# A change to a kernel

A Trainium2 kernel in raw Bass. Each change is traced through the code before it is run; then its result is given, and at the end why.

## The inputs

From the reference program:

~~~python
kernel_name = 'mk_dlrm_tower_d1_rec_r8_ae8b43'
~~~

The reference program's inputs, by name, type and shape:

~~~text
dense_ctx: float32 [512, 16]
ids: int32 [512, 39]
tbl_0: float32 [12500, 16]
tbl_1: float32 [12500, 16]
tbl_2: float32 [1000, 16]
tbl_3: float32 [1250, 16]
tbl_4: float32 [1250, 16]
tbl_5: float32 [1000, 16]
tbl_6: float32 [1250, 16]
tbl_7: float32 [125000, 16]
tbl_8: float32 [125000, 16]
tbl_9: float32 [1000, 16]
tbl_10: float32 [125000, 16]
tbl_11: float32 [125000, 16]
tbl_12: float32 [1250, 16]
tbl_13: float32 [125000, 16]
tbl_14: float32 [1250, 16]
tbl_15: float32 [1000, 16]
tbl_16: float32 [1250, 16]
tbl_17: float32 [12500, 16]
tbl_18: float32 [1000, 16]
tbl_19: float32 [12500, 16]
tbl_20: float32 [125000, 16]
tbl_21: float32 [1250, 16]
tbl_22: float32 [1250, 16]
tbl_23: float32 [12500, 16]
tbl_24: float32 [1000, 16]
tbl_25: float32 [1000, 16]
tbl_26: float32 [12500, 16]
tbl_27: float32 [1250, 16]
tbl_28: float32 [12500, 16]
tbl_29: float32 [125000, 16]
tbl_30: float32 [125000, 16]
tbl_31: float32 [12500, 16]
tbl_32: float32 [125000, 16]
tbl_33: float32 [125000, 16]
tbl_34: float32 [1250, 16]
tbl_35: float32 [12500, 16]
tbl_36: float32 [12500, 16]
tbl_37: float32 [1250, 16]
tbl_38: float32 [1000, 16]
W_top1: float32 [400, 512]
b_top1: float32 [512]
W_top2: float32 [512, 256]
b_top2: float32 [256]
W_top3: float32 [256, 1]
L0_rec_W0: float32 [128, 1521]
L0_rec_b0: float32 [128]
L0_rec_W1: float32 [128, 4992]
L0_rec_b1: float32 [128]
L0_rec_W2: float32 [128, 4992]
L0_rec_b2: float32 [128]
~~~

## The kernel

This version passes the check below. Parts that the changes do not touch are left out, as marked.

~~~python
from contextlib import ExitStack
import numpy as np
import concourse.bass as bass
from concourse import mybir
F32 = mybir.dt.float32
F32R = mybir.dt.float32r
I32 = mybir.dt.int32
ALU = mybir.AluOpType
ACT = mybir.ActivationFunctionType
AX_X = mybir.AxisListType.X
VOCABS = [12500, 12500, 1000, 1250, 1250, 1000, 1250, 125000, 125000, 1000, 125000, 125000, 1250,
          125000, 1250, 1000, 1250, 12500, 1000, 12500, 125000, 1250, 1250, 12500, 1000, 1000, 12500,
          1250, 12500, 125000, 125000, 12500, 125000, 125000, 1250, 12500, 12500, 1250, 1000]
B, FIELDS, D, H = 512, 39, 16, 128
CTX = 16
N1, N2 = 512, 256
COLS = B * D
CW = 512
CHUNKS = COLS // CW
CB = CW // D
HALF_CHUNKS = CHUNKS // 2
# ... lines 22 to 29 stand in the diff
QT = -(-SHIFTS // SPT)
QT_LAST = (SPT - 1) * FIELDS
X_ROWS = FIELDS + SPT * QT - 1
DUP = X_ROWS - FIELDS
# ... lines 34 to 57 stand in the diff
    return range(g * GF, min(FIELDS, (g + 1) * GF))
D_FIELDS = [j for g in D_GROUPS for j in fields_of(g)]
D_ENDS = [sum(len(fields_of(g)) for g in D_GROUPS[:d + 1]) for d in range(ND)]
# ... lines 61 to 67 stand in the diff
    with ExitStack() as stack:
        def sb(name, shape, dt=F32):
            return stack.enter_context(nc.sbuf_tensor(name, shape, dt))
        def ps(name):
            return stack.enter_context(nc.psum_tensor(name, [128, 512], F32))
        def sem(name):
            return stack.enter_context(nc.semaphore(name))
# ... lines 75 to 79 left out
        w0_sb = sb("w0_sb", [PK, QT, H])
# ... lines 81 to 83 left out
        bias_sb = sb("bias_sb", [128, 3])
        bias0d = sb("bias0d", [128, 1])
        bias2d = sb("bias2d", [128, 1])
        b1_rows = sb("b1_rows", [128, H])
        no_bias = sb("no_bias", [128, H])
        bt1_sb = sb("bt1_sb", [128, N1 // 128])
        bt2_sb = sb("bt2_sb", [128, N2 // 128])
        wt3_sb = sb("wt3_sb", [128, N2 // 128])
# ... lines 92 to 108 stand in the diff
        z = sb("z", [128, 3, B])
        w1_sb = g_sb[:, :, 0:H]
        w0b_sb = g_sb[0:PK, 0:QT, H:2 * H]
        h1 = products[:, 0:N1 // 128, :]
        h2 = products[:, N1 // 128:N1 // 128 + N2 // 128, :]
        y_sb = products[0:1, N1 // 128 + N2 // 128, :]
# ... lines 115 to 122 stand in the diff
        rows_picked = sem("rows_picked")
        gathered = [[sem(f"gathered_{half}{buf}") for buf in range(BUFS)] for half in ("first", "second")]
        written = [sem("written_first"), sem("written_second")]
        w0_loaded, late_loaded, small_loaded = sem("w0_loaded"), sem("late_loaded"), sem("small_loaded")
        w1_loaded = [sem(f"w1_loaded{part}") for part in range(3)]
# ... lines 128 to 134 stand in the diff
        transposed, xt_ready = sem("transposed"), sem("xt_ready")
        diag_copied = [sem("diag_copied_first"), sem("diag_copied_second")]
# ... lines 137 to 143 stand in the diff
        mlp_ready, mlp_stored = sem("mlp_ready"), sem("mlp_stored")
        mlp_loaded = sem("mlp_loaded")
        out_written = sem("out_written")
        block = stack.enter_context(nc.Block())
        def gathers_until(m):
            return 16 * HALF_G * (1 if isinstance(m, int) and m < BUFS else m - (BUFS - 2))
        @block.gpsimd
        def _(pool):
            def pick_rows(m, buf):
                ids_now = ids_sb[:, bass.ds(m, 1), :].rearrange("p a g -> p (a g)")
                nc.gpsimd.tensor_tensor(rows_now[:, buf, :], ids_now, bases_sb[:, :], ALU.add
                                        ).then_inc(rows_picked, 1)
                pool.wait_ge(rows_picked, m + 1)
                nc.gpsimd.tensor_tensor(passed[:, :], bases_sb[:, 0:1], bases_sb[:, 0:1], ALU.add)
            def gather(buf, g):
                parts = 128 if g < GATHERS - 1 else LAST_G
                nc.gpsimd.indirect_dma_start(
# ... lines 161 to 178 stand in the diff
                                pool.wait_ge(written[half], 32 * (n + 3))
                                if half == 0:
                                    pool.wait_ge(gathered[1][BUFS - 1], gathers_until(n + 2))
                                    pick_rows(n + 3, BUFS - 1)
                                else:
                                    nc.gpsimd.tensor_tensor(passed[:, :], bases_sb[:, 0:1], bases_sb[:, 0:1],
                                                            ALU.add)
                            gather(BUFS - 1, step)
# ... lines 187 to 197 left out
        def _(sp):
            def value(count):
                return count if isinstance(count, int) else sp.snap(sp.to_reg(count))
            def write_x(m, half, buf):
                there = value(gathers_until(m))
                sp.wait_ge(gathered[half][buf], there)
                def write(row, g0, g1, parts):
                    dst = bass.AP(x_rows.tensor, m * XC + row * CW, [[D, parts], [FPG * CW, g1 - g0], [1, D]])
                    sp.dma_start(dst, emb[0:parts, buf, g0:g1, :]).then_inc(written[half], 16)
                if half == 0:
                    write(0, 0, HALF_G, 128)
                    write(FIELDS, 0, HALF_G, 128)
# ... lines 210 to 241 stand in the diff
            sp.dma_start(ident[:, :], ident_in).then_inc(small_loaded, 16)
            sp.dma_start(mask[:, :], mask_in).then_inc(small_loaded, 16)
# ... lines 244 to 288 stand in the diff
            sp.wait_ge(mlp_stored, N1 // 128 + N2 // 128 + 1)
            sp.dma_start(out, y_sb[:, :]).then_inc(out_written, 16)
# ... lines 291 to 369 stand in the diff
            nc.vector.memset(diag[:, :, :, :], 0.0).then_inc(diag_zeroed, 1)
            dve.wait_ge(small_loaded, 64)
            nc.vector.tensor_scalar(bias0d[:, :], bias_sb[:, 0:1], float(D), None, ALU.mult)
            nc.vector.tensor_scalar(bias2d[:, :], bias_sb[:, 2:3], float(D), None, ALU.mult
                                    ).then_inc(bias_ready, 1)
            for part in range(3):
                j0, j1 = FIELDS * part // 3, FIELDS * (part + 1) // 3
                dve.wait_ge(w1_hi_ready, part + 1)
# ... lines 378 to 419 stand in the diff
                    bank, filled = d_ps[d % D_RING], d_filled
                    if d >= D_RING:
                        pe.wait_ge(vector_added, NDF * q + D_ENDS[d - D_RING])
                    elif not is_zero(q):
# ... lines 424 to 446 stand in the diff
                base = 0 if c0 < HALF_CHUNKS else HB
                pe.wait_ge(g_stored, BLKS * c1)
                if part == 0:
                    pe.wait_ge(late_loaded, 16 * (3 + HALF_CHUNKS))
                else:
                    pe.wait_ge(z3_stored, part)
                for j in range(FIELDS):
                    mm = nc.tensor.matmul(z3_ps[:, 0:(c1 - c0) * CB], w2_sb[:, j, :],
# ... lines 455 to 478 stand in the diff
            pe.wait_ge(w0_ready, 1)
            for t in range(QT):
# ... lines 481 to 495 stand in the diff
            pe.wait_ge(staged_ready, NA * (last_q + 1))
            def mlp1(mt, rows):
                cols = slice(128 * mt, 128 * (mt + 1))
                return nc.tensor.matmul(banks[mt][:, :], wt1_sb[:, rows, cols], z[:, rows, :],
                                        start=False, stop=(rows == 2))
            for mt in range(N1 // 128):
# ... lines 502 to 509 stand in the diff
                mlp1(mt, 1)
            pe.wait_ge(z3_stored, 3)
            for mt in range(N1 // 128):
                mlp1(mt, 2).then_inc(mlp_ready, 1)
            for mt in range(N2 // 128):
                for kt in range(N1 // 128):
                    if mt == 0:
                        pe.wait_ge(mlp_stored, kt + 1)
                    mm = nc.tensor.matmul(a_ps[1 + mt][:, :], wt2_sb[:, kt, 128 * mt:128 * (mt + 1)], h1[:, kt, :],
                                          start=(kt == 0), stop=(kt == N1 // 128 - 1))
                mm.then_inc(mlp_ready, 1)
            for kt in range(N2 // 128):
                pe.wait_ge(mlp_stored, N1 // 128 + kt + 1)
                mm = nc.tensor.matmul(g_ps[0:1, :], wt3_sb[:, kt:kt + 1], h2[:, kt, :],
                                      start=(kt == 0), stop=(kt == N2 // 128 - 1))
# ... lines 525 to 573 stand in the diff
            def store_z3(part):
                cols = slice(PARTS[part][0] * CB, PARTS[part][1] * CB)
# ... lines 576 to 601 stand in the diff
                j0, j1 = FIELDS * part // 3, FIELDS * (part + 1) // 3
                nc.scalar.dma_start(w1_sb[:, j0:j1, :], w1[:, j0:j1, :]).then_inc(w1_loaded[part], 16)
            act.wait_ge(small_loaded, 64)
            act.wait_ge(diag_zeroed, 1)
            for i in range(BLKS):
                last = nc.scalar.copy(diag[:, i, :, FIELDS], mask[:, :])
            last.then_inc(diag_set, 1)
            for part in range(3):
                j0, j1 = FIELDS * part // 3, FIELDS * (part + 1) // 3
                act.wait_ge(w1_loaded[part], 16)
                nc.scalar.copy(w1_hi[:, j0:j1, :], w1_sb[:, j0:j1, :]).then_inc(w1_hi_ready, 1)
            store_xt(0, 0)
# ... lines 614 to 628 stand in the diff
                act.wait_ge(mlp_ready, mt + 1)
                nc.scalar.activation(h1[:, mt, :], banks[mt][:, :], ACT.Relu, bias=bt1_sb[:, mt:mt + 1]
                                     ).then_inc(mlp_stored, 1)
            for mt in range(N2 // 128):
                act.wait_ge(mlp_ready, N1 // 128 + mt + 1)
                nc.scalar.activation(h2[:, mt, :], a_ps[1 + mt][:, :], ACT.Relu, bias=bt2_sb[:, mt:mt + 1]
                                     ).then_inc(mlp_stored, 1)
            act.wait_ge(mlp_ready, N1 // 128 + N2 // 128 + 1)
            nc.scalar.copy(y_sb[:, :], g_ps[0:1, :]).then_inc(mlp_stored, 1)
def kernel(**inputs):
    import concourse.bacc as bacc
    from concourse.bass_utils import run_bass_kernel_spmd
# ... lines 641 to 644 left out
    first = np.zeros(GATHERS * FPG, np.int32)
# ... lines 646 to 672 left out
    aps = {n.removesuffix("_dram"): nc.dram_tensor(n, v.shape, mybir.dt.from_np(v.dtype), kind="ExternalInput").ap()
           for n, v in arrays.items()}
    aps["x_rows"] = nc.dram_tensor("x_rows", (CHUNKS, XC), F32, kind="Internal").ap()
    aps["out"] = nc.dram_tensor("out_dram", (1, B), F32, kind="ExternalOutput").ap()
# ... lines 677 to 679 left out
~~~

## The check

Each version is built for the chip and then run in the instruction-level simulator with its race detector on. The run must end, and the outputs must be finite and agree with the reference within bounds. A version can fail by a data race, a semaphore race, a deadlock, NaN or inf, wrong values, a read of memory that it has not written, or a refusal by the build. The simulator fills memory that was never written with NaN and refuses most reads of bytes that still belong to an earlier tile.

## Change 1, to the kernel above

~~~diff
--- before.py
+++ after.py
@@ -22,8 +22,6 @@
 HB = B // 2
 BLK_B = 128 // D
 BLKS = CW // 128
-PAIRS = BLKS // 2
-PW = 2 * 128
 SHIFTS = FIELDS // 2 + 1
 SPT = 128 // FIELDS
 PK = SPT * FIELDS
@@ -34,24 +32,34 @@
 XC = X_ROWS * CW
 GF = 512 // H
 GROUPS = -(-FIELDS // GF)
-D_GROUPS = (1, 4, 7, 9)
-A_GROUPS = (0, 2, 3, 5, 6, 8)
+D_GROUPS = (1, 4, 6, 9)
+A_GROUPS = (0, 2, 3, 5, 7, 8)
 ND, NA = len(D_GROUPS), len(A_GROUPS)
-D_RING, A_RING = 2, 3
-ADDS = NA - 2
+D_RING, A_RING = 2, 4
+ADDS = 4
+KEEP = NA - ADDS
+PARTS_LEFT = 2 + KEEP * GF
 PARTS = [(0, HALF_CHUNKS), (HALF_CHUNKS, CHUNKS - 4), (CHUNKS - 4, CHUNKS)]
+PART_AT = {HALF_CHUNKS: 0, CHUNKS - 1: 1}
 FPG = 128 // CB
 GATHERS = -(-FIELDS // FPG)
 HALF_G = GATHERS // 2
 LAST_G = CB * (FIELDS - FPG * (GATHERS - 1))
 BUFS = 3
-L0_AT = {(1, 1): 0, (1, 4): 1, (1, 7): 2, (2, 1): 3, (2, 5): 4, (2, 8): 5, (3, 1): 6}
-TRANSPOSE_AT = (2, 3)
-G_AT = {2: 0, 6: 1}
-PRODUCTS_AT = {(1, 1): [0], (1, 2): [1], (1, 3): [2], (2, 1): [3], (2, 3): [4], (3, 0): [5], (3, 3): [6]}
-FIRST_PRODUCTS_AT = {(0, 2): [0], (0, 3): [1], (1, 0): [2], (1, 1): [3], (1, 2): [4], (1, 3): [5], (2, 1): [6]}
-SECOND_PRODUCTS_AT = {(3, 1): [0, 1], (3, 2): [2, 3], (3, 3): [4, 5, 6]}
-GATHER_AT = {(0, 2): 0, (0, 4): 1, (1, 2): 2, (1, 4): 3, (1, 3): 4, (2, 2): 5, (2, 4): 6, (3, 2): 7, (3, 3): 8, (3, 4): 9}
+L0_AT = {(1, 0): 0, (1, 3): 1, (1, 6): 2, (1, 9): 3, (2, 2): 4, (2, 5): 5, (2, 8): 6}
+LATE_L0_AT = {(1, 8): 0, (2, 0): 1, (2, 2): 2, (2, 4): 3, (2, 6): 4, (2, 8): 5, (3, 2): 6}
+TRANSPOSE_AT, FIRST_TRANSPOSE_AT = (0, 5), (1, 5)
+STORE_XT_AT, FIRST_STORE_XT_AT = (0, 4), (1, 4)
+LAYER2_AT, STORE_Z3_AT = (1, 2), (1, 1)
+G_AT, STORE_G_AT = 7, 5
+REDUCE_AT = 1
+HIGH_X1_AT, LOW_X1_AT, SUM_X1_AT = (3, 3), (3, 2), (0, 0)
+NEXT_PRODUCTS_AT = {(2, 2): 0, (2, 3): 1, (3, 0): 2, (3, 3): 3}
+PRODUCTS_AT = {(0, 2): 4, (0, 3): 5, (1, 0): 6}
+FIRST_PRODUCTS_AT = {(1, 0): 0, (1, 2): 1, (1, 3): 2, (2, 0): 3, (2, 2): 4, (2, 3): 5, (3, 0): 6}
+SECOND_PRODUCTS_AT = {(0, 0): 0, (0, 2): 1, (0, 3): 2, (1, 0): 3, (1, 2): 4, (1, 3): 5, (2, 0): 6}
+FIRST_TILES = 4
+GATHER_AT = {(0, 1): 0, (0, 3): 1, (1, 1): 2, (1, 2): 3, (1, 3): 4, (2, 1): 5, (2, 3): 6, (3, 1): 7, (3, 2): 8, (3, 3): 9}
 W2_STEP = FIELDS // HALF_CHUNKS + 1
 W2_FIRST = FIELDS - W2_STEP * (HALF_CHUNKS - 1)
 def fields_of(g):
@@ -61,7 +69,7 @@
 NDF = len(D_FIELDS)
 def is_zero(count):
     return isinstance(count, int) and count == 0
-assert ND % D_RING == 0 and NA % A_RING == 0 and sorted(D_GROUPS + A_GROUPS) == list(range(GROUPS))
+assert ND % D_RING == 0 and NA * BLKS % A_RING == 0 and sorted(D_GROUPS + A_GROUPS) == list(range(GROUPS))
 assert all(len(fields_of(g)) == GF for g in A_GROUPS) and DUP == FPG * HALF_G and W2_FIRST > 0
 def build(nc, ids, bases, tables, x_rows, w0a, w0b, w1, w2, biases, b1_row, ctx_in, wt1, wt1c, bt1, wt2, bt2, wt3,
           ident_in, mask_in, out):
@@ -92,17 +100,13 @@
         ident = sb("ident", [128, 128])
         mask = sb("mask", [128, BLK_B])
         shifted = sb("shifted", [128, QT, CW])
-        rows3 = sb("rows3", [PK, CW])
+        rows3 = sb("rows3", [PK, 2, CW])
         products = sb("products", [128, QT, CW])
-        x1_hi = sb("x1_hi", [128, CW], F32R)
-        x1_lo = sb("x1_lo", [128, CW], F32R)
+        x1_hi = sb("x1_hi", [128, 2, CW], F32R)
+        x1_lo = sb("x1_lo", [128, 2, CW], F32R)
         xrow = sb("xrow", [FIELDS, CW])
-        xt = sb("xt", [128, BLKS, FIELDS])
-        staged = sb("staged", [128, ADDS, GF, H])
-        staged_last = sb("staged_last", [128, PAIRS, 2, GF, H])
-        sums = sb("sums", [128, PAIRS, 2, GF, H])
-        acc = sb("acc", [128, PAIRS, 2, 2, H])
-        fold = sb("fold", [128, 2, 2, H])
+        xt = sb("xt", [128, 2, BLKS, FIELDS])
+        parts = sb("parts", [128, 2, 2 + NA * GF, H])
         x2t = sb("x2t", [128, 2, H])
         diag = sb("diag", [128, BLKS, BLK_B, FIELDS + 1])
         g_sb = sb("g_sb", [128, FIELDS, HB])
@@ -115,8 +119,8 @@
         wt1_sb = shifted[:, 0:3, :]
         wt2_sb = shifted[:, 3:5, :].rearrange("p a (t n) -> p (a t) n", n=N2)
         wt1c_sb, ctx_sb = shifted[0:CTX, 5, :], shifted[0:CTX, 6, :]
-        quad_ps, misc_ps, g_ps = ps("quad_ps"), ps("misc_ps"), ps("g_ps")
-        xt_ps, z3_ps = misc_ps[:, 0:BLKS * FIELDS], misc_ps[:, 256:512]
+        quad_ps, g_ps = ps("quad_ps"), ps("g_ps")
+        xt_ps, z3_ps = quad_ps[:, 0:BLKS * FIELDS], quad_ps[:, 256:512]
         d_ps = [ps(f"d_ps{r}") for r in range(D_RING)]
         a_ps = [ps(f"a_ps{r}") for r in range(A_RING)]
         ids_loaded = sem("ids_loaded")
@@ -128,7 +132,8 @@
         w0_ready, bias_ready = sem("w0_ready"), sem("bias_ready")
         w1_hi_ready, w1_lo_ready = sem("w1_hi_ready"), sem("w1_lo_ready")
         diag_zeroed, diag_set = sem("diag_zeroed"), sem("diag_set")
-        x_loaded, xrow_loaded = sem("x_loaded"), sem("xrow_loaded")
+        x_loaded = [sem("x_loaded_first"), sem("x_loaded_second")]
+        xrow_loaded = sem("xrow_loaded")
         products_ready, products_used = sem("products_ready"), sem("products_used")
         x1_hi_ready, x1_lo_ready = sem("x1_hi_ready"), sem("x1_lo_ready")
         z1_summed, z1_biased = sem("z1_summed"), sem("z1_biased")
@@ -137,7 +142,6 @@
         d_filled, a_filled = sem("d_filled"), sem("a_filled")
         vector_added, pool_added = sem("vector_added"), sem("pool_added")
         staged_ready = sem("staged_ready")
-        last_added, folded, acc_added = sem("last_added"), sem("folded"), sem("acc_added")
         x2t_ready = sem("x2t_ready")
         g_ready, g_stored = sem("g_ready"), sem("g_stored")
         z3_ready, z3_stored = sem("z3_ready"), sem("z3_stored")
@@ -161,18 +165,19 @@
                     out=emb[0:parts, buf, g, :], out_offset=None, in_=tables[:, :],
                     in_offset=bass.IndirectOffsetOnAxis(ap=rows_now[0:parts, buf, g:g + 1], axis=0),
                 ).then_inc(gathered[g // HALF_G][buf], 16)
-            def add(n, i, a):
+            def add(n, i, k):
                 q = BLKS * n + i
-                pool.wait_ge(staged_ready, NA * q + a + 1)
-                if a > 1:
-                    pool.wait_ge(pool_added, ADDS * q + a - 1)
-                now = sums[:, i // 2, i % 2, :, :]
-                nc.gpsimd.tensor_tensor(now, now, staged[:, a - 1, :, :], ALU.add).then_inc(pool_added, 1)
+                pool.wait_ge(staged_ready, NA * q + KEEP + k + 1)
+                if k >= KEEP:
+                    pool.wait_ge(pool_added, ADDS * q + k - KEEP + 1)
+                now, more = 2 + GF * (k % KEEP), 2 + GF * (KEEP + k)
+                nc.gpsimd.tensor_tensor(parts[:, i % 2, now:now + GF, :], parts[:, i % 2, now:now + GF, :],
+                                        parts[:, i % 2, more:more + GF, :], ALU.add).then_inc(pool_added, 1)
             def body(n, gathering=True):
                 for i in range(BLKS):
-                    for a in range(1, ADDS + 1):
-                        add(n, i, a)
-                        step = GATHER_AT.get((i, a))
+                    for k in range(ADDS):
+                        add(n, i, k)
+                        step = GATHER_AT.get((i, k))
                         if gathering and step is not None:
                             if step in (0, HALF_G):
                                 half = step // HALF_G
@@ -210,32 +215,41 @@
                 else:
                     write(FPG * HALF_G, HALF_G, GATHERS - 1, 128)
                     write(FPG * (GATHERS - 1), GATHERS - 1, GATHERS, LAST_G)
-            def load_x(m):
-                all_written, multiplied = value(32 * (m + 1)), value(QT * m)
+            def load_x(m, u):
+                all_written = value(32 * (m + 1))
+                first_multiplied, multiplied = value(QT * m - QT + FIRST_TILES), value(QT * m)
                 sp.wait_ge(written[0], all_written)
                 sp.wait_ge(written[1], all_written)
                 if not is_zero(m):
-                    sp.wait_ge(products_ready, multiplied)
-                for s in reversed(range(SPT)):
-                    rows = slice(FIELDS * s, FIELDS * (s + 1))
-                    src = bass.AP(x_rows.tensor, m * XC + s * QT * CW, [[CW, FIELDS], [CW, QT], [1, CW]])
-                    sp.dma_start(shifted[rows, :, :], src).then_inc(x_loaded, 16)
-                    src = bass.AP(x_rows.tensor, m * XC, [[CW, FIELDS], [1, CW]])
-                    sp.dma_start(rows3[rows, :], src).then_inc(x_loaded, 16)
+                    sp.wait_ge(products_ready, first_multiplied)
+                halves = ((0, FIRST_TILES), (FIRST_TILES, QT))
+                for half, (t0, t1) in enumerate(halves):
+                    if half == 1 and not is_zero(m):
+                        sp.wait_ge(products_ready, multiplied)
+                    for s in reversed(range(SPT)):
+                        rows = slice(FIELDS * s, FIELDS * (s + 1))
+                        src = bass.AP(x_rows.tensor, m * XC + (s * QT + t0) * CW, [[CW, FIELDS], [CW, t1 - t0], [1, CW]])
+                        sp.dma_start(shifted[rows, t0:t1, :], src).then_inc(x_loaded[half], 16)
+                        if half == 0:
+                            src = bass.AP(x_rows.tensor, m * XC, [[CW, FIELDS], [1, CW]])
+                            sp.dma_start(rows3[rows, u, :], src).then_inc(x_loaded[half], 16)
             def load_xrow(m):
+                all_written, before = value(32 * (m + 1)), value(m)
+                sp.wait_ge(written[0], all_written)
+                sp.wait_ge(written[1], all_written)
                 if not is_zero(m):
-                    sp.wait_ge(transposed, m)
+                    sp.wait_ge(transposed, before)
                 src = bass.AP(x_rows.tensor, m * XC, [[CW, FIELDS], [1, CW]])
                 sp.dma_start(xrow[:, :], src).then_inc(xrow_loaded, 16)
-            def copy_diag(P, pair):
-                transposed_now, taken_before = value(P + 1), value(2 * (P - 1))
+            def copy_diag(n, u, pair):
+                transposed_now, taken_before = value(n + 1), value(BLKS * (n - 1) + 2 * pair + 2)
                 sp.wait_ge(xt_ready, transposed_now)
-                if not (isinstance(P, int) and P < 2):
+                if not is_zero(n):
                     sp.wait_ge(g_ready, taken_before)
                 blks = slice(2 * pair, 2 * pair + 2)
                 for b in range(BLK_B):
                     rows = slice(D * b, D * (b + 1))
-                    sp.dma_start(diag[rows, blks, b, 0:FIELDS], xt[rows, blks, :]).then_inc(diag_copied[pair], 16)
+                    sp.dma_start(diag[rows, blks, b, 0:FIELDS], xt[rows, u, blks, :]).then_inc(diag_copied[pair], 16)
             sp.dma_start(ids_sb[:, :, :], ids).then_inc(ids_loaded, 16)
             sp.dma_start(bases_sb[:, :], bases).then_inc(ids_loaded, 16)
             sp.dma_start(bias_sb[:, :], biases).then_inc(small_loaded, 16)
@@ -244,45 +258,46 @@
             sp.dma_start(b1_rows[:, :], b1_row.to_broadcast([128, H])).then_inc(small_loaded, 16)
             write_x(0, 0, 0)
             write_x(0, 1, 0)
-            load_x(0)
             load_xrow(0)
+            load_x(0, 0)
             write_x(1, 0, 1)
             write_x(1, 1, 1)
-            load_x(1)
+            load_xrow(1)
+            load_x(1, 1)
             sp.wait_ge(diag_set, 1)
-            copy_diag(0, 0)
+            copy_diag(0, 0, 0)
             write_x(2, 0, 2)
-            def body(n, loading=True, writing=True, last=False):
+            def body(n, u, loading=True, writing=True, last=False):
                 if loading:
                     write_x(n + 2, 1, 2)
-                    load_x(n + 2)
-                copy_diag(PAIRS * n + 1, 1)
+                    load_xrow(n + 2)
+                    load_x(n + 2, u)
+                copy_diag(n, u, 1)
                 if last:
                     return
-                load_xrow(n + 1)
                 if writing:
                     write_x(n + 3, 0, 2)
-                copy_diag(PAIRS * (n + 1), 0)
-            copy_diag(1, 1)
-            load_xrow(1)
-            write_x(2, 1, 2)
-            load_x(2)
-            write_x(3, 0, 2)
-            copy_diag(PAIRS, 0)
+                copy_diag(n + 1, 1 - u, 0)
+            body(0, 0)
             late = ((bt1_sb[:, :], bt1), (bt2_sb[:, :], bt2), (wt3_sb[:, :], wt3))
             for dst, src in late:
                 sp.dma_start(dst, src).then_inc(late_loaded, 16)
             def load_w2(j, count):
                 sp.dma_start(w2_sb[:, bass.ds(j, count), :], w2[:, bass.ds(j, count), :]).then_inc(late_loaded, 16)
             load_w2(0, W2_FIRST)
-            with sp.Fori(1, HALF_CHUNKS) as n:
-                body(n)
-                load_w2(n * W2_STEP - (W2_STEP - W2_FIRST), W2_STEP)
-            with sp.Fori(HALF_CHUNKS, CHUNKS - 3) as n:
-                body(n)
-            body(CHUNKS - 3, writing=False)
-            body(CHUNKS - 2, loading=False, writing=False)
-            body(CHUNKS - 1, loading=False, writing=False, last=True)
+            body(1, 1)
+            load_w2(W2_FIRST, W2_STEP)
+            with sp.Fori(1, HALF_CHUNKS // 2) as h:
+                for u in range(2):
+                    body(2 * h + u, u)
+                    load_w2((2 * h + u) * W2_STEP - (W2_STEP - W2_FIRST), W2_STEP)
+            with sp.Fori(HALF_CHUNKS // 2, CHUNKS // 2 - 2) as h:
+                for u in range(2):
+                    body(2 * h + u, u)
+            body(CHUNKS - 4, 0)
+            body(CHUNKS - 3, 1, writing=False)
+            body(CHUNKS - 2, 0, loading=False, writing=False)
+            body(CHUNKS - 1, 1, loading=False, writing=False, last=True)
             sp.wait_ge(products_ready, QT * CHUNKS)
             for dst, src in ((wt1_sb, wt1), (wt1c_sb, wt1c), (wt2_sb, wt2), (ctx_sb, ctx_in)):
                 sp.dma_start(dst, src).then_inc(mlp_loaded, 16)
@@ -291,79 +306,61 @@
             sp.wait_ge(out_written, 16)
         @block.vector
         def _(dve):
-            def multiply_l0(m, t):
-                dve.wait_ge(x_loaded, 16 * 2 * SPT * (m + 1))
+            def multiply_l0(m, u, t):
+                if t < FIRST_TILES:
+                    dve.wait_ge(x_loaded[0], 16 * 2 * SPT * (m + 1))
+                else:
+                    dve.wait_ge(x_loaded[1], 16 * SPT * (m + 1))
                 if not is_zero(m):
                     dve.wait_ge(products_used, QT * (m - 1) + t + 1)
-                nc.vector.tensor_tensor(products[0:PK, t, :], shifted[0:PK, t, :], rows3[:, :], ALU.mult
+                nc.vector.tensor_tensor(products[0:PK, t, :], shifted[0:PK, t, :], rows3[:, u, :], ALU.mult
                                         ).then_inc(products_ready, 1)
-            def low_x1(n, pair):
-                cols = slice(PW * pair, PW * (pair + 1))
-                dve.wait_ge(x1_hi_ready, PAIRS * n + pair + 1)
-                nc.vector.scalar_tensor_tensor(x1_lo[:, cols], quad_ps[:, cols], bias_sb[:, 0:1],
-                                               x1_hi[:, cols].bitcast(F32), ALU.add, ALU.subtract
+            def low_x1(n, u):
+                dve.wait_ge(x1_hi_ready, n + 1)
+                nc.vector.scalar_tensor_tensor(x1_lo[:, u, :], quad_ps[:, :], bias_sb[:, 0:1],
+                                               x1_hi[:, u, :].bitcast(F32), ALU.add, ALU.subtract
                                                ).then_inc(x1_lo_ready, 1)
             def sum_x1(n):
                 nc.vector.tensor_reduce(z[:, 0, bass.ds(n * CB, CB)], quad_ps[:, :].rearrange("p (b d) -> p b d", d=D),
                                         AX_X, ALU.add).then_inc(z1_summed, 1)
-            def add_group(n, i, d):
-                q, P, pair, s = BLKS * n + i, PAIRS * n + i // 2, i // 2, i % 2
+            def add_group(n, u, i, d):
+                q = BLKS * n + i
                 dve.wait_ge(d_filled, ND * q + d + 1)
                 if d == 0:
-                    dve.wait_ge(xt_ready, P + 1)
-                    if not (isinstance(P, int) and P < 2):
-                        dve.wait_ge(acc_added, P - 1)
+                    if i == 0:
+                        dve.wait_ge(xt_ready, n + 1)
+                    if not (isinstance(q, int) and q < 2):
+                        dve.wait_ge(x2t_ready, q - 1)
                 for at, j in enumerate(fields_of(D_GROUPS[d])):
                     k = (D_ENDS[d - 1] if d else 0) + at
                     if k >= 2:
                         dve.wait_ge(vector_added, NDF * q + k - 1)
-                    now = acc[:, pair, s, k % 2, :]
+                    now = parts[:, i % 2, k % 2, :]
                     before = b1_rows[:, :] if k == 0 else no_bias[:, :] if k == 1 else now
-                    nc.vector.scalar_tensor_tensor(now, d_ps[d % D_RING][:, H * at:H * (at + 1)], xt[:, i, j:j + 1],
+                    nc.vector.scalar_tensor_tensor(now, d_ps[d % D_RING][:, H * at:H * (at + 1)], xt[:, u, i, j:j + 1],
                                                    before, ALU.mult, ALU.add).then_inc(vector_added, 1)
-            def add_last(P, pair):
-                dve.wait_ge(staged_ready, 2 * NA * (P + 1))
-                dve.wait_ge(pool_added, 2 * ADDS * (P + 1))
-                nc.vector.tensor_tensor(sums[:, pair, :, :, :], sums[:, pair, :, :, :], staged_last[:, pair, :, :, :],
-                                        ALU.add).then_inc(last_added, 1)
-            def fold_sums(P, pair):
-                dve.wait_ge(last_added, P + 1)
-                nc.vector.tensor_tensor(fold[:, :, :, :], sums[:, pair, :, 0:2, :], sums[:, pair, :, 2:4, :], ALU.add
-                                        ).then_inc(folded, 1)
-            def add_acc(P, pair):
-                dve.wait_ge(folded, P + 1)
-                dve.wait_ge(vector_added, 2 * NDF * (P + 1))
-                nc.vector.tensor_tensor(fold[:, :, :, :], fold[:, :, :, :], acc[:, pair, :, :, :], ALU.add
-                                        ).then_inc(acc_added, 1)
-            def finish(P):
-                dve.wait_ge(acc_added, P + 1)
-                if not is_zero(P):
-                    dve.wait_ge(g_ready, 2 * P)
-                nc.vector.tensor_tensor(x2t[:, :, :], fold[:, :, 0, :], fold[:, :, 1, :], ALU.add
-                                        ).then_inc(x2t_ready, 1)
-            def body(n, first=False, last=False, products_at=()):
+            def reduce_parts(n, i):
+                q = BLKS * n + i
+                dve.wait_ge(staged_ready, NA * (q + 1))
+                dve.wait_ge(vector_added, NDF * (q + 1))
+                dve.wait_ge(pool_added, ADDS * (q + 1))
+                if not (isinstance(q, int) and q < 2):
+                    dve.wait_ge(g_ready, q - 1)
+                nc.vector.tensor_reduce(x2t[:, i % 2, :], parts[:, i % 2, 0:PARTS_LEFT, :].rearrange("p k h -> p h k"),
+                                        AX_X, ALU.add).then_inc(x2t_ready, 1)
+            def body(n, u, products_at, first=False, last=False):
                 for i in range(BLKS):
-                    P, pair = PAIRS * n + i // 2, i // 2
                     for d in range(ND):
-                        add_group(n, i, d)
-                        if i % 2 == 0 and not (first and i == 0):
-                            if d == 0:
-                                add_last(P - 1, 1 - pair)
-                            elif d == 1:
-                                fold_sums(P - 1, 1 - pair)
-                            elif d == 2:
-                                add_acc(P - 1, 1 - pair)
-                            else:
-                                finish(P - 1)
-                        if (i, d) == (0, 1):
-                            low_x1(n, 1)
-                        if (i, d) == (0, 3):
+                        add_group(n, u, i, d)
+                        if d == REDUCE_AT and not (first and i == 0):
+                            reduce_parts(n - (i == 0), (i - 1) % BLKS)
+                        if (i, d) == SUM_X1_AT:
                             sum_x1(n)
-                        if (i, d) == (3, 2) and not last:
-                            low_x1(n + 1, 0)
+                        if (i, d) == LOW_X1_AT and not last:
+                            low_x1(n + 1, 1 - u)
                         for m, at in products_at:
-                            for t in at.get((i, d), ()):
-                                multiply_l0(m, t)
+                            if (i, d) in at:
+                                multiply_l0(n + m, (u + m) % 2, at[i, d])
             dve.wait_ge(w0_loaded, 32)
             nc.vector.tensor_tensor(w0_sb[:, :, :], w0_sb[:, :, :], w0b_sb, ALU.add).then_inc(w0_ready, 1)
             nc.vector.memset(no_bias[:, :], 0.0)
@@ -378,42 +375,41 @@
                 nc.vector.tensor_tensor(w1_lo[:, j0:j1, :], w1_sb[:, j0:j1, :], w1_hi[:, j0:j1, :].bitcast(F32),
                                         ALU.subtract).then_inc(w1_lo_ready, 1)
             for t in range(QT):
-                multiply_l0(0, t)
+                multiply_l0(0, 0, t)
             low_x1(0, 0)
-            body(0, first=True, products_at=((1, FIRST_PRODUCTS_AT), (2, SECOND_PRODUCTS_AT)))
-            with dve.Fori(1, CHUNKS - 2) as n:
-                body(n, products_at=((n + 2, PRODUCTS_AT),))
-            body(CHUNKS - 2)
-            body(CHUNKS - 1, last=True)
+            ahead = (1, PRODUCTS_AT), (2, NEXT_PRODUCTS_AT)
+            body(0, 0, [(1, FIRST_PRODUCTS_AT)], first=True)
+            body(1, 1, [(1, SECOND_PRODUCTS_AT), (2, NEXT_PRODUCTS_AT)])
+            with dve.Fori(1, CHUNKS // 2 - 1) as h:
+                for u in range(2):
+                    body(2 * h + u, u, ahead)
+            body(CHUNKS - 2, 0, [(1, PRODUCTS_AT)])
+            body(CHUNKS - 1, 1, [], last=True)
             dve.wait_ge(z1_summed, CHUNKS)
             nc.vector.tensor_scalar(z[:, 0, :], z[:, 0, :], bias0d[:, :], None, ALU.add).then_inc(z1_biased, 1)
-            P = PAIRS * CHUNKS - 1
-            add_last(P, 1)
-            fold_sums(P, 1)
-            add_acc(P, 1)
-            finish(P)
+            reduce_parts(CHUNKS - 1, BLKS - 1)
         @block.tensor
         def _(pe):
             def layer0(m, t):
-                if t == 0 and not is_zero(m):
-                    pe.wait_ge(z1_summed, m)
-                parts = PK if t < QT - 1 else QT_LAST
+                if t == 0:
+                    pe.wait_ge(xt_ready, m + 1)
+                rows = PK if t < QT - 1 else QT_LAST
                 pe.wait_ge(products_ready, QT * m + t + 1)
-                nc.tensor.matmul(quad_ps[:, :], w0_sb[0:parts, t, :], products[0:parts, t, :],
+                nc.tensor.matmul(quad_ps[:, :], w0_sb[0:rows, t, :], products[0:rows, t, :],
                                  start=(t == 0), stop=(t == QT - 1)).then_inc(products_used, 1)
             def wait_for_xrow(m):
                 pe.wait_ge(xrow_loaded, 16 * (m + 1))
                 if not is_zero(m):
-                    pe.wait_ge(xt_ready, PAIRS * m)
+                    pe.wait_ge(z1_summed, m)
             def transposes(m):
                 for i in range(BLKS):
                     mm = nc.tensor.transpose(xt_ps[:, FIELDS * i:FIELDS * (i + 1)],
                                              xrow[:, 128 * i:128 * (i + 1)], ident[0:FIELDS, 0:FIELDS])
                 mm.then_inc(transposed, 1)
-            def layer1(n, i, g):
+            def layer1(n, u, i, g):
                 q = BLKS * n + i
-                if g == 0 and i % 2 == 0:
-                    pe.wait_ge(x1_lo_ready, PAIRS * n + i // 2 + 1)
+                if g == 0 and i == 0:
+                    pe.wait_ge(x1_lo_ready, n + 1)
                 fields = fields_of(g)
                 if g in D_GROUPS:
                     d = D_GROUPS.index(g)
@@ -424,23 +420,23 @@
                         pe.wait_ge(vector_added, NDF * (q - 1) + D_ENDS[ND - D_RING + d])
                 else:
                     a = A_GROUPS.index(g)
-                    bank, filled = a_ps[a % A_RING], a_filled
+                    bank, filled = a_ps[(NA * i + a) % A_RING], a_filled
                     if a >= A_RING or not is_zero(q):
                         pe.wait_ge(staged_ready, NA * q + a - A_RING + 1)
                 cols = slice(128 * i, 128 * (i + 1))
                 for step, (x, w) in enumerate(((x1_hi, w1_hi), (x1_hi, w1_lo), (x1_lo, w1_hi))):
-                    mm = nc.tensor.matmul(bank[:, 0:H * len(fields)], x[:, cols],
+                    mm = nc.tensor.matmul(bank[:, 0:H * len(fields)], x[:, u, cols],
                                           w[:, fields[0]:fields[-1] + 1, :].rearrange("p j h -> p (j h)"),
                                           start=(step == 0), stop=(step == 2))
                 mm.then_inc(filled, 1)
-            def g_block(n, P, pair, s):
-                if s == 0:
-                    pe.wait_ge(diag_copied[pair], 16 * BLK_B * (n + 1))
-                    pe.wait_ge(x2t_ready, P + 1)
-                if not (is_zero(P) and s == 0):
-                    pe.wait_ge(g_stored, 2 * P + s)
-                nc.tensor.matmul(g_ps[:, 0:(FIELDS + 1) * BLK_B], x2t[:, s, :],
-                                 diag[:, 2 * pair + s, :, :].rearrange("p b j -> p (b j)"),
+            def g_block(n, i):
+                q = BLKS * n + i
+                pe.wait_ge(diag_copied[i // 2], 16 * BLK_B * (n + 1))
+                pe.wait_ge(x2t_ready, q + 1)
+                if not is_zero(q):
+                    pe.wait_ge(g_stored, q)
+                nc.tensor.matmul(g_ps[:, 0:(FIELDS + 1) * BLK_B], x2t[:, i % 2, :],
+                                 diag[:, i, :, :].rearrange("p b j -> p (b j)"),
                                  start=True, stop=True).then_inc(g_ready, 1)
             def layer2(part):
                 c0, c1 = PARTS[part]
@@ -455,24 +451,27 @@
                                           g_sb[:, j, c0 * CB - base:c1 * CB - base],
                                           start=(j == 0), stop=(j == FIELDS - 1))
                 mm.then_inc(z3_ready, 1)
-            def body(n, first=False, last=False, part=None):
+            def body(n, u, first=False, last=False):
+                part = PART_AT.get(n) if isinstance(n, int) else None
+                l0_at = LATE_L0_AT if first or part is not None else L0_AT
+                transpose_at = FIRST_TRANSPOSE_AT if first else TRANSPOSE_AT
                 for i in range(BLKS):
-                    P, pair = PAIRS * n + i // 2, i // 2
-                    if i == 2 and part is not None:
-                        pe.wait_ge(xt_ready, PAIRS * (n + 1))
-                        layer2(part)
                     for g in range(GROUPS):
-                        if not last and (i, g) == TRANSPOSE_AT:
+                        if not last and (i, g) == transpose_at:
                             wait_for_xrow(n + 1)
-                            if part is not None:
+                        if part is not None and (i, g) == LAYER2_AT:
+                            if not last:
+                                pe.wait_ge(xt_ready, n + 2)
+                            layer2(part)
+                        layer1(n, u, i, g)
+                        if not last and (i, g) == transpose_at:
+                            transposes(n + 1)
+                        if not last and (i, g) in l0_at:
+                            if part is not None and l0_at[i, g] == 0:
                                 pe.wait_ge(z3_stored, part + 1)
-                        layer1(n, i, g)
-                        if not last and (i, g) in L0_AT:
-                            layer0(n + 1, L0_AT[i, g])
-                        if not last and (i, g) == TRANSPOSE_AT:
-                            transposes(n + 1)
-                        if i % 2 == 1 and g in G_AT and not (first and i == 1):
-                            g_block(n - (pair == 0), P - 1, 1 - pair, G_AT[g])
+                            layer0(n + 1, l0_at[i, g])
+                        if g == G_AT and not (first and i == 0):
+                            g_block(n - (i == 0), (i - 1) % BLKS)
             pe.wait_ge(small_loaded, 64)
             wait_for_xrow(0)
             transposes(0)
@@ -481,15 +480,20 @@
                 layer0(0, t)
             pe.wait_ge(diag_set, 1)
             pe.wait_ge(w1_lo_ready, 3)
-            body(0, first=True)
-            with pe.Fori(1, HALF_CHUNKS) as n:
-                body(n)
-            body(HALF_CHUNKS, part=0)
-            with pe.Fori(HALF_CHUNKS + 1, CHUNKS - 1) as n:
-                body(n)
-            body(CHUNKS - 1, last=True, part=1)
+            body(0, 0, first=True)
+            body(1, 1)
+            with pe.Fori(1, HALF_CHUNKS // 2) as h:
+                for u in range(2):
+                    body(2 * h + u, u)
+            body(HALF_CHUNKS, 0)
+            body(HALF_CHUNKS + 1, 1)
+            with pe.Fori(HALF_CHUNKS // 2 + 1, CHUNKS // 2 - 1) as h:
+                for u in range(2):
+                    body(2 * h + u, u)
+            body(CHUNKS - 2, 0)
+            body(CHUNKS - 1, 1, last=True)
             banks = [quad_ps, d_ps[0], d_ps[1], a_ps[0]]
-            last_q, last_p = BLKS * CHUNKS - 1, PAIRS * CHUNKS - 1
+            last_q = BLKS * CHUNKS - 1
             pe.wait_ge(mlp_loaded, 16 * 4)
             pe.wait_ge(z1_biased, 1)
             pe.wait_ge(vector_added, NDF * (last_q + 1))
@@ -502,8 +506,7 @@
                 nc.tensor.matmul(banks[mt][:, :], wt1c_sb[:, 128 * mt:128 * (mt + 1)], ctx_sb[:, :],
                                  start=True, stop=False)
                 mlp1(mt, 0)
-            for s in range(2):
-                g_block(CHUNKS - 1, last_p, 1, s)
+            g_block(CHUNKS - 1, BLKS - 1)
             layer2(2)
             pe.wait_ge(g_stored, BLKS * CHUNKS)
             for mt in range(N1 // 128):
@@ -525,49 +528,33 @@
             mm.then_inc(mlp_ready, 1)
         @block.scalar
         def _(act):
-            def high_x1(n, pair):
-                P = PAIRS * n + pair
-                cols = slice(PW * pair, PW * (pair + 1))
+            def high_x1(n, u):
                 act.wait_ge(products_used, QT * (n + 1))
-                if pair == 1:
-                    act.wait_ge(x1_lo_ready, P)
-                if not (isinstance(n, int) and n == 0):
-                    act.wait_ge(d_filled, 2 * ND * (P - 1))
-                nc.scalar.activation(x1_hi[:, cols], quad_ps[:, cols], ACT.Identity, bias=bias_sb[:, 0:1]
+                nc.scalar.activation(x1_hi[:, u, :], quad_ps[:, :], ACT.Identity, bias=bias_sb[:, 0:1]
                                      ).then_inc(x1_hi_ready, 1)
-            def store_xt(n, pair):
-                P = PAIRS * n + pair
-                blks = slice(2 * pair, 2 * pair + 2)
+            def store_xt(n, u):
                 act.wait_ge(transposed, n + 1)
-                if not (isinstance(n, int) and n == 0):
-                    act.wait_ge(vector_added, 2 * NDF * (P - 1))
-                    act.wait_ge(diag_copied[pair], 16 * BLK_B * n)
-                nc.scalar.copy(xt[:, blks, :], xt_ps[:, 2 * pair * FIELDS:2 * (pair + 1) * FIELDS]
-                               .rearrange("p (i j) -> p i j", j=FIELDS)).then_inc(xt_ready, 1)
-            def stage(n, i, a):
-                q, P, pair, s = BLKS * n + i, PAIRS * n + i // 2, i // 2, i % 2
+                if not (isinstance(n, int) and n < 2):
+                    act.wait_ge(vector_added, NDF * BLKS * (n - 1))
+                    act.wait_ge(diag_copied[0], 16 * BLK_B * (n - 1))
+                    act.wait_ge(diag_copied[1], 16 * BLK_B * (n - 1))
+                nc.scalar.copy(xt[:, u, :, :], xt_ps.rearrange("p (i j) -> p i j", j=FIELDS)).then_inc(xt_ready, 1)
+            def stage(n, u, i, a):
+                q = BLKS * n + i
                 act.wait_ge(a_filled, NA * q + a + 1)
                 if a == 0:
-                    act.wait_ge(xt_ready, P + 1)
-                    target = sums[:, pair, s, :, :]
-                    if not (isinstance(P, int) and P < 2):
-                        act.wait_ge(folded, P - 1)
-                elif a == NA - 1:
-                    target = staged_last[:, pair, s, :, :]
-                    if not (isinstance(P, int) and P < 2):
-                        act.wait_ge(last_added, P - 1)
-                else:
-                    target = staged[:, a - 1, :, :]
-                    if not is_zero(q):
-                        act.wait_ge(pool_added, ADDS * (q - 1) + a)
+                    if i == 0:
+                        act.wait_ge(xt_ready, n + 1)
+                    if not (isinstance(q, int) and q < 2):
+                        act.wait_ge(x2t_ready, q - 1)
                 for at, j in enumerate(fields_of(A_GROUPS[a])):
-                    last = nc.scalar.activation(target[:, at, :], a_ps[a % A_RING][:, H * at:H * (at + 1)],
-                                                ACT.Copy, scale=xt[:, i, j:j + 1])
+                    last = nc.scalar.activation(parts[:, i % 2, 2 + GF * a + at, :],
+                                                a_ps[(NA * i + a) % A_RING][:, H * at:H * (at + 1)],
+                                                ACT.Copy, scale=xt[:, u, i, j:j + 1])
                 last.then_inc(staged_ready, 1)
-            def store_g(n, pair, s, half):
-                P = PAIRS * n + pair
-                col = n * CB + (2 * pair + s) * BLK_B
-                act.wait_ge(g_ready, 2 * P + s + 1)
+            def store_g(n, i, half):
+                col = n * CB + i * BLK_B
+                act.wait_ge(g_ready, BLKS * n + i + 1)
                 g = g_ps[:, 0:(FIELDS + 1) * BLK_B].rearrange("p (b j) -> p j b", b=BLK_B)
                 nc.scalar.copy(g_sb[:, :, bass.ds(col - half * HB, BLK_B)], g[:, 0:FIELDS, :])
                 nc.scalar.copy(z[:, 1, bass.ds(col, BLK_B)], g[:, FIELDS, :]).then_inc(g_stored, 1)
@@ -576,26 +563,20 @@
                 act.wait_ge(z3_ready, part + 1)
                 nc.scalar.activation(z[:, 2, cols], z3_ps[:, 0:cols.stop - cols.start], ACT.Identity, bias=bias2d[:, :]
                                      ).then_inc(z3_stored, 1)
-            def body(n, half, first=False, last=False, half_before=None, part=None):
+            def body(n, u, half, first=False, last=False, half_before=None):
+                part = PART_AT.get(n) if isinstance(n, int) else None
                 for i in range(BLKS):
-                    pair = i // 2
                     for a in range(NA):
-                        stage(n, i, a)
-                        if (i, a) == (0, 0):
-                            high_x1(n, 1)
-                        if (i, a) == (0, 2):
-                            store_xt(n, 1)
-                        if (i, a) == (2, 0) and part is not None:
+                        stage(n, u, i, a)
+                        if part is not None and (i, a) == STORE_Z3_AT:
                             store_z3(part)
-                        if (i, a) == (3, 2) and not last:
-                            high_x1(n + 1, 0)
-                        if (i, a) == (3, 3) and not last:
-                            store_xt(n + 1, 0)
-                        if a in (2, 5) and i % 2 == 1 and not (first and i == 1):
-                            if pair == 0:
-                                store_g(n - 1, 1, a == 5, half if half_before is None else half_before)
-                            else:
-                                store_g(n, 0, a == 5, half)
+                        if (i, a) == (FIRST_STORE_XT_AT if first else STORE_XT_AT) and not last:
+                            store_xt(n + 1, 1 - u)
+                        if (i, a) == HIGH_X1_AT and not last:
+                            high_x1(n + 1, 1 - u)
+                        if a == STORE_G_AT and not (first and i == 0):
+                            before = half if half_before is None or i > 0 else half_before
+                            store_g(n - (i == 0), (i - 1) % BLKS, before)
             nc.scalar.dma_start(w0_sb[:, :, :], w0a).then_inc(w0_loaded, 16)
             nc.scalar.dma_start(w0b_sb, w0b).then_inc(w0_loaded, 16)
             for part in range(3):
@@ -614,15 +595,19 @@
             act.wait_ge(bias_ready, 1)
             high_x1(0, 0)
             act.wait_ge(w1_lo_ready, 3)
-            body(0, 0, first=True)
-            with act.Fori(1, HALF_CHUNKS) as n:
-                body(n, 0)
-            body(HALF_CHUNKS, 1, half_before=0, part=0)
-            with act.Fori(HALF_CHUNKS + 1, CHUNKS - 1) as n:
-                body(n, 1)
-            body(CHUNKS - 1, 1, last=True, part=1)
-            for s in range(2):
-                store_g(CHUNKS - 1, 1, s, 1)
+            body(0, 0, 0, first=True)
+            body(1, 1, 0)
+            with act.Fori(1, HALF_CHUNKS // 2) as h:
+                for u in range(2):
+                    body(2 * h + u, u, 0)
+            body(HALF_CHUNKS, 0, 1, half_before=0)
+            body(HALF_CHUNKS + 1, 1, 1)
+            with act.Fori(HALF_CHUNKS // 2 + 1, CHUNKS // 2 - 1) as h:
+                for u in range(2):
+                    body(2 * h + u, u, 1)
+            body(CHUNKS - 2, 0, 1)
+            body(CHUNKS - 1, 1, 1, last=True)
+            store_g(CHUNKS - 1, BLKS - 1, 1)
             store_z3(2)
             banks = [quad_ps, d_ps[0], d_ps[1], a_ps[0]]
             for mt in range(N1 // 128):
~~~

### Trace

1. The diff, hunk by hunk.
 - Constants: D_GROUPS/A_GROUPS, A_RING 3 to 4, ADDS, KEEP, PARTS_LEFT, PART_AT and the schedule tables.
 - Assert: NA * BLKS % A_RING.
 - SBUF: rows3, x1_hi, x1_lo, xt gain two buffers; `parts` replaces staged, staged_last, sums, acc, fold.
 - PSUM: `misc_ps` goes; xt_ps and z3_ps become slices of quad_ps; a fourth a_ps.
 - Semaphores: x_loaded split in two; last_added, folded, acc_added removed.
 - Pool: `add` folds inside `parts`.
 - SP: load_x in two halves, load_xrow earlier, copy_diag by chunk, loops unrolled by two.
 - DVE: whole-chunk low_x1, add_group into parts, reduce_parts.
 - PE: layer0 waits xt_ready, wait_for_xrow waits z1_summed, layer2 moved, g_block per block.
 - PE tail: one g_block before `layer2(2)`.
 - ACT: whole-chunk high_x1 and store_xt, stage into parts, tail of one store_g.

2. Space and shapes. CHUNKS=16, CB=32, BLKS=4, QT=7, NA=6, NDF=15, D_ENDS=4,8,12,15. PSUM is quad, g, two d, four a: eight 2 KiB banks, exactly full. In SBUF, 30 KiB of sums leave, 26 KiB of `parts` (2*26*512 bytes) arrive, and 6 KiB plus 624 bytes of double buffering are added: about 2.6 KiB growth. The total cannot be formed from the printed lines. 24 % 4 = 0, so the assert holds.

3. Does Pool read `parts` before ACT writes it? For q=0, k=0: wait staged_ready 3, slots 2..5 += 10..13. k=1: wait 4, 6..9 += 14..17. k=2: wait 5 and pool_added 1, 2..5 += 18..21. k=3: wait 6 and pool_added 2, 6..9 += 22..25. reduce_parts takes slots 0..9 after staged 6, vector_added 15, pool_added 4. All ten slots are written. Reuse at q=2: stage and add_group wait `x2t_ready, q - 1` = 1, the reduction of block 0. Closed.

4. x2t and g_ps. reduce_parts(q) waits g_ready q-1, so block q-2 has left slot q%2. DVE reduces block q-1 at (q, d=1), PE consumes it at g=7 and ACT stores it after a=5; PE group 8 feeds that stage and follows group 7. No cycle appears.

5. Loads. load_x(m) waits products_ready 7m-3 for tiles 0..3 and 7m for tiles 4..6. At m=2 the values are 11 and 14, so the chunk 1 tiles were read. rows3 alternates, and chunk m-2 is finished by then. Multiplies wait 96(m+1) on x_loaded[0] and 48(m+1) on x_loaded[1]; chunk m+1 cannot post to either before chunk m's full count was consumed. In body(n), DVE wants tile 0 of n+2 at (2,2); SP's load_xrow(n+2) needs transposed n+2, made by PE at (0,5). That is earlier, so no deadlock.

6. copy_diag(n, u, pair) waits xt_ready n+1 and g_ready 4(n-1)+2*pair+2: for n=8, pair 0, 30, given by PE body 7 at (2,7). store_xt(n+1) waits vector_added 60n and both diag_copied counts of chunk n-1. ACT's own scale reads of that buffer are covered too: at (0,5) PE waits staged_ready 24n before transposes(n+1), whose count store_xt(n+1) waits for. Closed.

7. quad_ps in a steady body: is each change of owner ordered? low_x1(n) follows x1_hi_ready, so the ACT and DVE reads do not overlap. sum_x1(n) follows on DVE at (0,0). PE transposes(n+1) wait `z1_summed, m` = n+1. store_xt waits transposed n+2. layer0(n+1,0) waits `xt_ready, m + 1` = n+2. high_x1 waits products_used 7(n+2). Each handover has a wait.

8. layer2(0), body 8: before layer1(1,2), PE waits xt_ready 10 and g_stored 32; ACT supplies these at (0,4) and (0,5). store_z3(0) follows stage (1,1), whose group 2 comes after layer2. layer0 t=0 at (1,8) waits z3_stored 1. w2 has arrived: counts 4 + 7*5 = 39 fields in eight loads, giving 16*11.

9. layer2(1), body 15: with last=True no transposes wait on z1_summed. Could layer2 overwrite quad_ps while sum_x1(15) reads it? PE group 9 of block 0 waits vector_added through D_ENDS[1], an add that DVE issues after sum_x1 at (0,0). DVE is strict FIFO in the Trainium skill's TensorE page, and the starts are separated by the pipe flush that its VectorE page describes, so the later completion covers the sum. This closes, if thinly.

10. The tail. The diff leaves `banks = [quad_ps, d_ps[0], d_ps[1], a_ps[0]]`. PE issues `matmul(banks[mt]..., start=True, stop=False)` and `mlp1(mt, 0)`, then `g_block(CHUNKS - 1, BLKS - 1)`, then `layer2(2)`. With mt=0 an accumulation over quad_ps[:, 0:512] is open. Does layer2(2) still use another bank? Its output is z3_ps[:, 0:128], now quad_ps[:, 256:384]; formerly it lay in misc_ps. Its j=0 matmul has start=True. The Trainium skill's PSUM page says such a matmul clears the written bits of the whole 2 KiB bank on the quadrants written. The following mlp1(0, 1), with start=False, then overwrites the other columns, losing the context and first terms, and adds onto z3 in columns 256:384. The numbers are already ruined.

11. Is there also an unordered access at that place? After layer2(2), PE waits only `g_stored, BLKS * CHUNKS` = 64, then issues mlp1(0, 1) into all 512 columns of quad_ps. ACT runs `store_g(CHUNKS - 1, BLKS - 1, 1)`, which supplies 64, then `store_z3(2)`, which waits z3_ready 3 and reads quad_ps[:, 256:384]. PE waits z3_stored 3 only after all mlp1(mt, 1). Nothing orders PE's write against ACT's read. ACT's wait orders its read after layer2(2), but the next PE write is free. g_stored is posted before layer2's 39 matmuls end, so mlp1(0, 1) follows them directly while ACT is just starting its read.

12. Could some other wait separate them? `mlp_loaded`, `z1_biased`, `vector_added` and `staged_ready` all stand before the context matmuls, and none is raised by store_z3(2). The read and the write share bytes, bank and quadrants, on two engines. The Trainium skill's PSUM page calls such simultaneous access of TensorE and ScalarE a collision.

13. Weighing. Rings, parts, loads and diag reuse close. Two faults stem from z3_ps moving into quad_ps: the destroyed accumulation of the first MLP bank, and the unordered write by mlp1(0, 1) against the read by store_z3(2), which the race detector meets during the run. The race lacks any ordering on every schedule and comes before the output comparison. The forecast is a data race on quad_ps, with wrong values as the alternative.

Verdict before the run: it fails with a data race (chance of passing: 4 in 100).

### Result

The version deadlocked.

~~~text
DeadlockException: Deadlock detected!
simulate(): machine quiescent with 42 timeline(s) still parked — deadlock:
  core 0 I-1478: parked on SemWait { wait: SyncWait { sync_type: semaphore, id: 135, ant_name: Some("d_filled"), wait_mode: sem_ge_imm, wait_value: Some(12), wait_reg: None }, receive_overhead_ns: 11 }
  core 0 I-211: parked on SemWait { wait: SyncWait { sync_type: semaphore, id: 139, ant_name: Some("staged_ready"), wait_mode: sem_ge_imm, wait_value: Some(21), wait_reg: None }, receive_overhead_ns: 35 }
  core 0 I-2990: parked on SemWait { wait: SyncWait { sync_type: semaphore, id: 125, ant_name: Some("products_ready"), wait_mode: sem_ge_imm, wait_value: Some(13), wait_reg: None }, receive_overhead_ns: 29 }
[cut]
~~~

## Trying a fix

The cut message shows three waits. DVE wants `d_filled` 12 = 4*2+3+1: block 2, d=3, group 9. PE wants `products_ready` 13 = 7*1+5+1: `layer0(1, 5)`. Pool wants `staged_ready` 21: q=3, k=0, a consequence. `LATE_L0_AT` puts tile 5 at (2, 8), before group 9; `FIRST_PRODUCTS_AT` makes it at (2, 3), after `add_group` has consumed group 9. The new entry `(2, 8): 5` closes the cycle. Tile 5 must follow group 9; (2, 9) supplies that without moving DVE work. The other entries of both first tables, and those for chunk 2, are in order. Separately, steps 10 and 11 hold: `layer2(2)` shares `quad_ps` with an open MLP bank. The idle `a_ps[3]` must replace it in both `banks` lists.

~~~diff
--- before.py
+++ after.py
@@ -48,5 +48,5 @@
 BUFS = 3
 L0_AT = {(1, 0): 0, (1, 3): 1, (1, 6): 2, (1, 9): 3, (2, 2): 4, (2, 5): 5, (2, 8): 6}
-LATE_L0_AT = {(1, 8): 0, (2, 0): 1, (2, 2): 2, (2, 4): 3, (2, 6): 4, (2, 8): 5, (3, 2): 6}
+LATE_L0_AT = {(1, 8): 0, (2, 0): 1, (2, 2): 2, (2, 4): 3, (2, 6): 4, (2, 9): 5, (3, 2): 6}
 TRANSPOSE_AT, FIRST_TRANSPOSE_AT = (0, 5), (1, 5)
 STORE_XT_AT, FIRST_STORE_XT_AT = (0, 4), (1, 4)
@@ -493,5 +493,5 @@
             body(CHUNKS - 2, 0)
             body(CHUNKS - 1, 1, last=True)
-            banks = [quad_ps, d_ps[0], d_ps[1], a_ps[0]]
+            banks = [a_ps[3], d_ps[0], d_ps[1], a_ps[0]]
             last_q = BLKS * CHUNKS - 1
             pe.wait_ge(mlp_loaded, 16 * 4)
@@ -610,5 +610,5 @@
             store_g(CHUNKS - 1, BLKS - 1, 1)
             store_z3(2)
-            banks = [quad_ps, d_ps[0], d_ps[1], a_ps[0]]
+            banks = [a_ps[3], d_ps[0], d_ps[1], a_ps[0]]
             for mt in range(N1 // 128):
                 act.wait_ge(mlp_ready, mt + 1)
~~~

At (2, 9) group 9 is issued before PE waits for tile 5, so DVE can pass `d_filled` 12 and multiply. Tile 6 at (3, 2) stays later, and body 8 has its products in time. `a_ps[3]` is drained by the final `staged_ready` wait, and the second MLP uses only `a_ps[1]` and `a_ps[2]`. No space or count changes. The remaining risk is a fault later in the double-buffered loops, which the early deadlock kept from running. Chance of passing: 83 in 100.

The patched version passed the check.

The run confirms that the waits can be met and that no second fault shows; the patched version was not run on a chip. The table entry cures the deadlock and keeps the change's schedule, with tile 5 one group later, also in body 8. The bank edits ran only with it, so neither is proven alone. "must replace it" is too strong: issuing the last `g_block` and `layer2(2)` before the context matmuls, with a wait for `z3_stored` 3 between them and the first write of the MLP to `quad_ps`, would also separate the uses.

## Why change 1 failed

PE and DVE each run their instructions in program order, so a tile's use has to stand after every group that its producer must first receive. Before the change the tables kept that: in the first body tile 5 was made at `(1, 3)` and used at `(2, 8)`. The place of the use is therefore not new, although the section on the fix calls it a new entry: the table is new, and what moved is the product, from `(1, 3)` to `(2, 3)`.

The tail has a second rule: while an accumulation is open in a bank, a `start=True` matmul of another group on the same quadrants clears its written bits, and no wait mends that; a read by another engine there has to be ordered by waits against PE's writes before and after it. `misc_ps` had kept z3 apart.

A chip would be harmed by the first fault: these are real semaphore waits, and the cycle leaves them unmet there too, so the kernel would hang (not run).

The trace in hindsight. Step 5 compared DVE's products with SP's loads and closed with "so no deadlock". No step set `FIRST_PRODUCTS_AT` beside `LATE_L0_AT`. Step 8 opened the late table only for t=0 of body 8, and step 7 checked ownership of `quad_ps`, not whether PE's waits could be met. It was assumed that each product comes before its use; seven pairs for body 0 would have shown the one that does not.

Step 13 is false in saying that the race would be met: the run stops in chunk 0, so the tail is never reached. The accumulation and race of steps 10 and 11 follow from the printed code, but no run showed them. The patched version has neither: its first MLP bank is `a_ps[3]`, and the tail leaves `quad_ps` to z3.

Step 9 leans on the pipe flush; the VectorE page says an instruction that is not held starts earlier. Only strict FIFO order is left to support it. The patched version runs that code unchanged, and the race detector did not object.

To carry over. When a change re-times two engines by separate tables, list for each item the group after which it is used and the last group its producer must have received. An item whose producer needs a group queued after the use is a certain deadlock, and the special first body needs its own list.
